# A change to a kernel

A Trainium2 kernel in Tile for eight cores. Each change is traced through the code before it is run; then its result is given, and at the end why.

## The inputs

From the reference program:

~~~python
kernel_name = 'mk_sandwich_d1_jaxref_r2_cc0a2e'
_drawn_inputs = setup_float32
def setup_float32(seed: int=0):
    np.random.seed(seed)
    _w = jnp.asarray
    def _L0_attn_setup():
        import jax, jax.numpy as jnp
        import numpy as np
        B, S, D = (8, 1024, 512)
        key = jax.random.key(0)
        x = jax.random.normal(key, (B, S, D), dtype=jnp.float32)
        return {'x': x}
    _L0_attn_in = _L0_attn_setup()
    def _L0_ffn_setup():
        import jax, jax.numpy as jnp
        import numpy as np
        NUM_EXPERTS = 8
        TOP_K = 2
        D_MODEL = 512
        EXPERT_CAP = 256
        B, S = (4, 1024)
        key = jax.random.key(0)
        ks = jax.random.split(key, 4)
        scale = 1.0 / np.sqrt(D_MODEL)
        x = jax.random.normal(ks[0], (B, S, D_MODEL), dtype=jnp.float32)
        gate_w = jax.random.normal(ks[1], (D_MODEL, NUM_EXPERTS), dtype=jnp.float32) * scale
        w1 = jax.random.normal(ks[2], (NUM_EXPERTS, D_MODEL, EXPERT_CAP), dtype=jnp.float32) * scale
        b1 = jnp.zeros((NUM_EXPERTS, EXPERT_CAP), dtype=jnp.float32)
        w2 = jax.random.normal(ks[3], (NUM_EXPERTS, EXPERT_CAP, D_MODEL), dtype=jnp.float32) * (1.0 / np.sqrt(EXPERT_CAP))
        b2 = jnp.zeros((NUM_EXPERTS, D_MODEL), dtype=jnp.float32)
        return {'x': x, 'gate_w': gate_w, 'w1': w1, 'b1': b1, 'w2': w2, 'b2': b2}
    _L0_ffn_in = _L0_ffn_setup()
    _d = {'L0_attn_x': _L0_attn_in['x'], 'L0_ffn_gate_w': _L0_ffn_in['gate_w'], 'L0_ffn_w1': _L0_ffn_in['w1'], 'L0_ffn_b1': _L0_ffn_in['b1'], 'L0_ffn_w2': _L0_ffn_in['w2'], 'L0_ffn_b2': _L0_ffn_in['b2']}
    _x0 = _d['L0_attn_x']
    _d['L0_attn_x'] = jax.random.normal(jax.random.fold_in(jax.random.key(0), 1), (8, 1024, 512), dtype=_x0.dtype)
    del _x0
    return _d
def setup_float32(seed=0):
    import zlib
    import numpy as np
    out = dict(_drawn_inputs(seed))
    spreads = {'L0_ffn_b1': (0.0, 0.1), 'L0_ffn_b2': (0.0, 0.1)}
    factors = {}
    for name, (base, spread) in spreads.items():
        noise = np.random.default_rng([zlib.crc32(name.encode()), seed]).standard_normal(out[name].shape)
        drawn = base * np.exp(spread * noise) if base else spread * noise
        out[name] = jnp.asarray(drawn.astype(out[name].dtype))
    for name, factor in factors.items():
        out[name] = (out[name] * factor).astype(out[name].dtype)
    return out
def setup_inputs():
    return {k: jnp.asarray(v).astype(jnp.bfloat16) for k, v in setup_float32(0).items()}
~~~

## The kernel

This version passes the check below.

~~~python
import contextlib
import concourse.bass as bass
from concourse import mybir
from concourse.libnrt import (
    PhysicalAddress,
    get_dma_mask_from_physical,
    logical_to_physical_core_id,
)
from concourse.masks import make_identity
ACT = mybir.ActivationFunctionType
ALU = mybir.AluOpType
AX = mybir.AxisListType
ET = mybir.EngineType
BF = mybir.dt.bfloat16
F32 = mybir.dt.float32
I32 = mybir.dt.int32
U32 = mybir.dt.uint32
EPS = 1e-5
NE = 8
D = 512
NT = 8
def input_shard_spec():
    return {"L0_attn_x": (("core_a", "core_b", "hbm"), None, None)}
def kernel(tc, ins, outs):
    nc = tc.nc
    x, gw = ins["L0_attn_x"], ins["L0_ffn_gate_w"]
    w1, b1, w2, b2 = ins["L0_ffn_w1"], ins["L0_ffn_b1"], ins["L0_ffn_w2"], ins["L0_ffn_b2"]
    out = outs[0]
    V, A, G, T, S = nc.vector, nc.scalar, nc.gpsimd, nc.tensor, nc.sync
    groups = [[0, 1], [2, 3, 4], [5, 6, 7]]
    onchip = (0, 2)
    group_of = {i: n for n, g in enumerate(groups) for i in g}
    CAP = [128 * len(g) for g in groups]
    with (
        tc.tile_pool(name="const", bufs=1) as cp,
        tc.tile_pool(name="big", bufs=1) as bp,
        tc.tile_pool(name="work", bufs=3) as wp,
        tc.tile_pool(name="small", bufs=4) as sp,
        tc.tile_pool(name="dram", bufs=1, space=bass.MemoryType.DRAM) as dp,
        tc.psum_pool(name="ps1", bufs=1) as ps1,
        contextlib.ExitStack() as pools,
    ):
        recv = bp.tile([128, 7, NT, D], BF, name="recv")
        xs = bp.tile([128, NT, D], BF, name="xs")
        gws = cp.tile([128, 4, NE], BF, name="gws")
        b1s = cp.tile([128, NE, 2], BF, name="b1s")
        w1s = bp.tile([128, NE * 1024], BF, name="w1s")
        w2s = bp.tile([128, NE * 1024], BF, name="w2s")
        b2B = bp.tile([128, NE * D], BF, name="b2B")
        xg = [dp.tile([NE * c, D], BF, name=f"xg{g}") for g, c in enumerate(CAP)]
        yg = [dp.tile([NE * c, D], BF, name=f"yg{g}") for g, c in enumerate(CAP)]
        zt = cp.tile([128, D], BF, name="zt")
        G.memset(zt[:], 0.0)
        for t in range(NT):
            S.dma_start(out=xs[:, t, :], in_=x[0, t * 128:(t + 1) * 128, :])
        with nc.allow_non_contiguous_dma("small weights"):
            S.dma_start(out=gws[:], in_=gw.rearrange("(k p) e -> p k e", p=128))
            S.dma_start(out=b1s[:], in_=b1.rearrange("e (c p) -> p e c", p=128))
        x1 = bp.tile([128, NT, D], F32, name="x1")
        xT = x1[:, 0:4].rearrange("p a b -> p (a b)").bitcast(BF).rearrange("p (k t) -> p k t", k=4)
        for h in range(2):
            S.dma_start_transpose(out=xT[:, :, h * 512:(h + 1) * 512], in_=x[0, h * 512:(h + 1) * 512, :])
        def zero(g):
            S.dma_start(out=xg[g][0:1024, :].rearrange("(p r) d -> p r d", p=128),
                        in_=zt[:].unsqueeze(1).to_broadcast([128, 8, D]))
        for g in range(3):
            zero(g)
        for e in range(NE):
            S.dma_start(out=w1s[:, e * 1024:(e + 1) * 1024].rearrange("p (k h) -> p k h", k=4),
                        in_=w1[e].rearrange("(k p) h -> p k h", p=128))
        for e in range(NE):
            S.dma_start(out=w2s[:, e * 1024:(e + 1) * 1024].rearrange("p (c d) -> p c d", c=2),
                        in_=w2[e].rearrange("(c p) d -> p c d", p=128))
        S.dma_start(out=b2B[:], in_=b2[:, :].flatten().partition_broadcast(128))
        ident = cp.tile([128, 128], BF, name="ident")
        make_identity(nc, ident[:])
        neg_half = cp.tile([128, 8], F32, name="neg_half")
        G.memset(neg_half[:], -0.5)
        ones_b = cp.tile([128, 128], BF, name="ones_b")
        G.memset(ones_b[:], 1.0)
        xnT = bp.tile([128, 4, 1024], BF, name="xnT")
        P = bp.tile([128, NT, 1024], BF, name="P")
        vhi = bp.tile([128, NT, D], BF, name="vhi")
        xth = xnT[:].rearrange("p k (a b) -> p (k a) b", a=2)
        ob = vhi
        mv0 = cp.tile([128, NT, 2], F32, name="mv0")
        r0 = cp.tile([128, NT], F32, name="r0")
        nb0 = cp.tile([128, NT], F32, name="nb0")
        xG = cp.tile([128, NT, NE], F32, name="xG")
        vG = cp.tile([128, NT, 2, NE], BF, name="vG")
        banks = [ps1.tile([128, 512], F32, name=f"bank{i}") for i in range(2)]
        turns = {"t": 0, "m": 0, "s": 0, "c": 0}
        def tp_turn(bank=None):
            turns["t"] += 1
            b = bank if bank is not None else turns["t"] % 2
            o = turns["t"] // 2 % 2 * 256 if bank is None else 0
            v = banks[b][:, o:o + 256]
            return v.bitcast(BF).rearrange("p (k c) -> p k c", k=4)
        def h_turn():
            turns["m"] += 1
            o = turns["m"] // 2 % 2 * 256
            return banks[turns["m"] % 2][:, o:o + 256].rearrange("p (a b) -> p a b", b=128)
        def m_turn(n, w, bank=None):
            if bank is not None:
                turns["c"] += 1
                o = 256 + turns["c"] % 8 * 32
                return banks[bank][:, o:o + n * w].rearrange("p (a b) -> p a b", b=w)
            turns["s"] += 1
            o = turns["s"] // 2 % 8 * 64
            return banks[turns["s"] % 2][:, o:o + n * w].rearrange("p (a b) -> p a b", b=w)
        def stats(mv, src):
            st = sp.tile([128, 6], F32, name="st")
            V.bn_stats(st[:], src)
            V.bn_aggr(mv, st[:])
        def norm_pair(t0):
            p2 = slice(t0, t0 + 2)
            V.scalar_tensor_tensor(nb0[:, p2], mv0[:, p2, 0], -1.0, r0[:, p2], ALU.mult, ALU.mult)
            for t in (t0, t0 + 1):
                xn = wp.tile([128, D], BF, name="xn")
                if t % 2 == 0:
                    V.tensor_scalar(xn[:], xs[:, t, :], mv0[:, t, 0:1], r0[:, t:t + 1], ALU.subtract, ALU.mult)
                else:
                    A.activation(xn[:], xs[:, t, :], ACT.Identity, bias=nb0[:, t:t + 1], scale=r0[:, t:t + 1])
                tp = tp_turn()
                for k in range(4):
                    T.transpose(tp[:, k, :], xn[:, k * 128:(k + 1) * 128], ident[:])
                A.copy(xnT[:, :, t * 128:(t + 1) * 128], tp)
        with tc.manual_schedule(engines={ET.DVE}):
            for t0 in range(0, NT, 2):
                for t in (t0, t0 + 1):
                    stats(mv0[:, t, :], xs[:, t, :])
                ve = sp.tile([128, 2], F32, name="ve")
                G.tensor_scalar(ve[:], mv0[:, t0:t0 + 2, 1], EPS, None, ALU.add)
                G.tensor_tensor(r0[:, t0:t0 + 2], ve[:], neg_half[:, 0:2], ALU.pow)
                if t0 >= 2:
                    norm_pair(t0 - 2)
            norm_pair(NT - 2)
        upper = cp.tile([128, 128], BF, name="upper")
        G.affine_select(upper[:], ones_b[:], pattern=[[1, 128]], compare_op=ALU.is_gt, fill=0.0,
                        base=0, channel_multiplier=-1)
        iota8 = cp.tile([128, NE], F32, name="iota8")
        G.iota(iota8[:], pattern=[[1, NE]], base=0, channel_multiplier=0,
               allow_small_or_imprecise_dtypes=True)
        row = cp.tile([128, 1], F32, name="row")
        G.iota(row[:], pattern=[[1, 1]], base=-128, channel_multiplier=1, allow_small_or_imprecise_dtypes=True)
        b1f = cp.tile([128, NE * 2], F32, name="b1f")
        G.tensor_copy(b1f[:], b1s[:].rearrange("p e c -> p (e c)"))
        gmp = m_turn(1, NE)[:, 0]
        for k in range(4):
            T.matmul(gmp, lhsT=ones_b[:], rhs=gws[:, k, :], start=(k == 0), stop=(k == 3))
        gm = cp.tile([128, NE], F32, name="gm")
        V.tensor_scalar(gm[:], gmp, 1.0 / D, None, ALU.mult)
        gc = cp.tile([128, 4, NE], F32, name="gc")
        V.tensor_tensor(gc[:], gws[:], gm[:].unsqueeze(1).to_broadcast([128, 4, NE]), ALU.subtract)
        gcb = cp.tile([128, 4, 2, NE], BF, name="gcb")
        V.tensor_copy(gcb[:, :, 0, :], gc[:])
        V.tensor_tensor(gcb[:, :, 1, :], gc[:], gcb[:, :, 0, :], ALU.subtract)
        scores_pool = contextlib.ExitStack()
        ps2 = scores_pool.enter_context(tc.psum_pool(name="ps2", bufs=3))
        for j in range(NT):
            s = ps2.tile([128, 2, 512], F32, name="s")
            mh = sp.tile([128, 2], F32, name="mh")
            for h in range(2):
                for k in range(4):
                    T.matmul(s[:, h, :], lhsT=xnT[:, k, j * 128:(j + 1) * 128],
                             rhs=xnT[:, k, h * 512:(h + 1) * 512], start=(k == 0), stop=(k == 3))
                V.reduce_max(mh[:, h:h + 1], s[:, h, :], axis=AX.X, negate=True)
            nm = sp.tile([128, 1], F32, name="nm")
            V.tensor_tensor(nm[:], mh[:, 0:1], mh[:, 1:2], ALU.min)
            sm = sp.tile([128, 1], F32, name="sm")
            A.activation(P[:, j, :], s[:].rearrange("p a b -> p (a b)"), ACT.Exp, bias=nm[:], accum_out=sm[:])
            a = sp.tile([128, 1], F32, name="a")
            V.reciprocal(a[:], sm[:])
            V.tensor_mul(a[:], a[:], r0[:, j:j + 1])
            eng = G if j < 5 else V
            eng.tensor_scalar(vhi[:, j, :], xs[:, j, :], mv0[:, j, 0:1], a[:], ALU.subtract, ALU.mult)
            xgp = m_turn(1, NE)[:, 0]
            for k in range(4):
                for hl in range(2):
                    T.matmul(xgp, lhsT=xT[:, k, j * 128:(j + 1) * 128], rhs=gcb[:, k, hl, :],
                             start=(k == 0 and hl == 0), stop=(k == 3 and hl == 1))
            V.tensor_copy(xG[:, j, :], xgp)
            vg = sp.tile([128, NE], F32, name="vg")
            V.tensor_scalar(vg[:], xG[:, j, :], a[:], None, ALU.mult)
            V.tensor_copy(vG[:, j, 0, :], vg[:])
            V.tensor_tensor(vG[:, j, 1, :], vg[:], vG[:, j, 0, :], ALU.subtract)
        scores_pool.close()
        ps3 = pools.enter_context(tc.psum_pool(name="ps3", bufs=5))
        banks.append(pools.enter_context(tc.psum_pool(name="ps4", bufs=1)).tile([128, 512], F32, name="bank2"))
        nmx = cp.tile([128, NT], F32, name="nmx")
        V.tensor_scalar(nmx[:], mv0[:, :, 0], -1.0, None, ALU.mult)
        tws = cp.tile([128, NT], F32, name="tws")
        tw2 = cp.tile([128, NT], F32, name="tw2")
        xslot = cp.tile([128, NT, 2], U32, name="xslot")
        pos = cp.tile([128, NT, 2], F32, name="pos")
        idf = cp.tile([128, NT, 2], F32, name="idf")
        selb = cp.tile([128, NT, NE], BF, name="selb")
        val = cp.tile([128, NT, NE], BF, name="val")
        oh = cp.tile([128, NT, 2, NE], BF, name="oh")
        mxs = cp.tile([128, NT, 8], F32, name="mxs")
        r2s = cp.tile([128, NT], F32, name="r2s")
        ctx = {}
        def context_mm(i0, j_outer=False):
            c = [ps3.tile([128, D], F32, name="c") for _ in range(2)]
            m = m_turn(2, NE)
            def gate(q):
                sl = slice((i0 + q) * 128, (i0 + q + 1) * 128)
                for j in range(NT):
                    for hl in range(2):
                        T.matmul(m[:, q, :], lhsT=P[:, j, sl], rhs=vG[:, j, hl, :],
                                 start=(j == 0 and hl == 0), stop=(j == NT - 1 and hl == 1))
            def main(q, j):
                sl = slice((i0 + q) * 128, (i0 + q + 1) * 128)
                T.matmul(c[q][:], lhsT=P[:, j, sl], rhs=vhi[:, j, :], start=(j == 0), stop=(j == NT - 1))
            if j_outer:
                for j in range(NT):
                    main(0, j)
                    main(1, j)
                gate(0)
                gate(1)
            else:
                for q in range(2):
                    for j in range(NT):
                        main(q, j)
                    gate(q)
            ctx[i0] = [c, m, sp.tile([128, 2], F32, name="vc"), sp.tile([128, 2], F32, name="rc"),
                       sp.tile([128, 2], F32, name="ss"), sp.tile([128, 2], F32, name="nbc")]
        def context_v(i0, q):
            c, m, vc, r, ss, nb = ctx[i0]
            sq = wp.tile([128, D], BF, name="sq", bufs=2)
            A.activation(sq[:], c[q][:], ACT.Square, accum_out=vc[:, q:q + 1])
        def context_r(i0):
            c, m, vc, r, ss, nb = ctx[i0]
            G.tensor_scalar(vc[:], vc[:], 1.0 / D, EPS, ALU.mult, ALU.add)
            G.tensor_tensor(r[:], vc[:], neg_half[:, 0:2], ALU.pow)
            if i0 == 6:
                mS = sp.tile([128, 2, NE], F32, name="mS", bufs=1)
                A.copy(mS[:], m)
                ctx[i0][1] = mS
        def context_x(i0):
            c, m, vc, r, ss, nb = ctx[i0]
            for q in range(2):
                i = i0 + q
                V.scalar_tensor_tensor(x1[:, i, :], c[q][:], r[:, q:q + 1], xs[:, i, :], ALU.mult, ALU.add)
                sq = wp.tile([128, D], BF, name="sq", bufs=2)
                A.activation(sq[:], x1[:, i, :], ACT.Square, bias=nmx[:, i:i + 1], accum_out=ss[:, q:q + 1])
        def context_r2(i0):
            c, m, vc, r, ss, nb = ctx[i0]
            p2 = slice(i0, i0 + 2)
            G.tensor_scalar(ss[:], ss[:], 1.0 / D, EPS, ALU.mult, ALU.add)
            r2 = r2s[:, p2]
            G.tensor_tensor(r2, ss[:], neg_half[:, 0:2], ALU.pow)
            G.tensor_tensor(nb[:], nmx[:, p2], r2, ALU.mult)
        def context_n(i0):
            nb = ctx[i0][5]
            for q in range(2):
                A.activation(xth[:, i0 + q, :], x1[:, i0 + q, :], ACT.Identity, bias=nb[:, q:q + 1],
                             scale=r2s[:, i0 + q:i0 + q + 1])
        def context_g(i0):
            c, m, vc, r, ss, nb = ctx[i0]
            p2 = slice(i0, i0 + 2)
            lg = sp.tile([128, 2, NE], F32, name="lg")
            ix = sp.tile([128, 2, 8], U32, name="ix")
            for q in range(2):
                V.scalar_tensor_tensor(lg[:, q, :], m[:, q, :], r[:, q:q + 1], xG[:, i0 + q, :], ALU.mult, ALU.add)
            for q in range(2):
                V.max(mxs[:, i0 + q, :], lg[:, q, :])
            for q in range(2):
                V.max_index(ix[:, q, :], mxs[:, i0 + q, :], lg[:, q, :])
            V.tensor_copy(idf[:, p2], ix[:, :, 0:2])
            o = oh[:, p2]
            V.tensor_tensor(o.rearrange("p a b e -> p (a b) e"), iota8[:].unsqueeze(1).to_broadcast([128, 4, NE]),
                            idf[:, p2].rearrange("p a b -> p (a b)").unsqueeze(2).to_broadcast([128, 4, NE]),
                            ALU.is_equal)
            V.tensor_tensor(selb[:, p2, :], o[:, :, 0, :], o[:, :, 1, :], ALU.add)
        pres = {}
        def count_before(tiles):
            pre = m_turn(len(tiles), NE, 2)
            for q, i in enumerate(tiles):
                g = groups[group_of[i]]
                T.matmul(pre[:, q, :], lhsT=upper[:], rhs=selb[:, i, :], start=True, stop=(i == g[0]))
                for u in g[:g.index(i)]:
                    T.matmul(pre[:, q, :], lhsT=ones_b[:], rhs=selb[:, u, :], start=False, stop=(u == i - 1))
            pres[tiles[0]] = pre
        def slots(tiles):
            n, i0, pre = len(tiles), tiles[0], pres.pop(tiles[0])
            pt = slice(i0, i0 + n)
            V.scalar_tensor_tensor(val[:, pt], selb[:, pt], -128.0, pre, ALU.mult, ALU.add)
            pr = sp.tile([128, 2, 2, NE], F32, name="pr")
            for k in range(2):
                V.tensor_tensor(pr[:, 0:n, k, :], oh[:, pt, k, :], pre, ALU.mult)
            V.reduce_sum(pos[:, pt].rearrange("p a b -> p (a b)"),
                         pr[:, 0:n].rearrange("p a b e -> p (a b) e"), axis=AX.X)
            pi = sp.tile([128, 2, 2], I32, name="pi")
            V.tensor_copy(pi[:, 0:n], pos[:, pt])
            xf = sp.tile([128, 2, 2], F32, name="xf")
            V.scalar_tensor_tensor(xf[:, 0:n], idf[:, pt], 128.0, pos[:, pt], ALU.mult, ALU.add)
            V.tensor_scalar(pi[:, 0:n], pi[:, 0:n], 7, None, ALU.arith_shift_right)
            V.scalar_tensor_tensor(xslot[:, pt], pi[:, 0:n], 896.0, xf[:, 0:n], ALU.mult, ALU.add)
        scat = [[] for _ in groups]
        def scatter(i):
            gi = group_of[i]
            for k in range(2):
                ins_ = G.indirect_dma_start(
                    out=xg[gi][:, :], out_offset=bass.IndirectOffsetOnAxis(ap=xslot[:, i, k:k + 1], axis=0),
                    in_=xth[:, i, :], in_offset=None)
                for prev in scat[gi]:
                    tc.declare_no_dep(ins_.ins, prev.ins, reason="scatters write disjoint rows")
                scat[gi].append(ins_)
        dmx = cp.tile([128, NT, 8], F32, name="dmx")
        es = cp.tile([128, NT, 8], F32, name="es")
        def gate_probs(t0, t1):
            n = t1 - t0
            d = dmx[:, t0:t1]
            V.tensor_tensor(d, mxs[:, t0:t1], mxs[:, t0:t1, 0:1].to_broadcast([128, n, 8]), ALU.subtract)
            V.tensor_tensor(d, d, r2s[:, t0:t1].unsqueeze(2).to_broadcast([128, n, 8]), ALU.mult)
            A.activation(d, d, ACT.Tanh, scale=0.5)
            e = es[:, t0:t1]
            V.tensor_scalar(e, d, -1.0, 1.0, ALU.mult, ALU.add)
            V.reciprocal(e, e)
            V.scalar_tensor_tensor(e, d, 1.0, e, ALU.add, ALU.mult)
        def token_weights(t0, t1):
            se = sp.tile([128, NT], F32, name="se", bufs=1)
            V.reduce_sum(se[:, t0:t1], es[:, t0:t1], axis=AX.X)
            V.reciprocal(se[:, t0:t1], se[:, t0:t1])
            V.tensor_add(tws[:, t0:t1], es[:, t0:t1, 0], es[:, t0:t1, 1])
            V.tensor_mul(tws[:, t0:t1], tws[:, t0:t1], se[:, t0:t1])
            V.tensor_mul(tw2[:, t0:t1], tws[:, t0:t1], tws[:, t0:t1])
        state = {}
        xbs = {}
        ysbs = {}
        Pt = P[:].rearrange("p a b -> p (a b)")
        Q = 4
        xs0 = bp.tile([128, 2 * Q * D], BF, name="xs0")
        xst = [xs0[:], Pt[:, 0:2 * Q * D], Pt[:, 2 * Q * D:4 * Q * D]]
        def fetch(gi, h):
            xb = xst[gi][:, h * Q * D:(h + 1) * Q * D].rearrange("p (k t) -> p k t", k=4)
            S.dma_start_transpose(out=xb, in_=xg[gi][h * 512:(h + 1) * 512, :])
            for q in range(Q):
                xbs[gi, h * Q + q] = xb[:, :, q * 128:(q + 1) * 128]
        def stage_h(gi, b):
            xb = xbs.pop((gi, b))
            h = h_turn()
            for c2 in range(2):
                for k in range(4):
                    o = b * 1024 + k * 256 + c2 * 128
                    T.matmul(h[:, c2, :], lhsT=w1s[:, o:o + 128], rhs=xb[:, k, :], start=(k == 0), stop=(k == 3))
            hT = wp.tile([128, 2, 128], BF, name="hT")
            for c2 in range(2):
                A.activation(hT[:, c2, :], h[:, c2, :], ACT.Gelu, bias=b1f[:, b * 2 + c2:b * 2 + c2 + 1])
            state[gi, b] = hT
        def stage_y(gi, b):
            hT = state.pop((gi, b))
            q = b % 2
            y = ps3.tile([128, D], F32, name="c")
            if gi in onchip:
                ysb = yall[:, b, :]
            else:
                if q == 0:
                    ysbs[gi, b // 2] = wp.tile([128, 2, D], BF, name="ysb", bufs=2)
                ysb = ysbs[gi, b // 2][:, q, :]
            for c2 in range(2):
                o = b * 1024 + c2 * 512
                T.matmul(y[:], lhsT=hT[:, c2, :], rhs=w2s[:, o:o + 512], start=(c2 == 0), stop=(c2 == 1))
            V.tensor_tensor(ysb, y[:], b2B[:, b * 512:(b + 1) * 512], ALU.add)
            if q == 1 and gi not in onchip:
                stores.append((gi, b))
        stores = []
        yall = bp.tile([128, NE, D], BF, name="yall")
        selT = {}
        def select(i):
            bs = wp.tile([128, NE, 128], BF, name="bs", bufs=2)
            for h in range(2):
                bc = ps3.tile([128, 4, 128], F32, name="c")
                for e in range(4):
                    T.matmul(bc[:, e, :], lhsT=val[:, i, h * 4 + e:h * 4 + e + 1].to_broadcast([128, 128]),
                             rhs=ident[:], start=True, stop=True)
                A.copy(bs[:, h * 4:h * 4 + 4, :], bc[:])
            st = wp.tile([128, NE, 128], BF, name="selT")
            V.tensor_scalar(st[:], bs[:], row[:], None, ALU.is_equal)
            selT[i] = st
        def combine_pe(i):
            st = selT.pop(i)
            f = ps3.tile([128, D], F32, name="c")
            for e in range(NE):
                T.matmul(f[:], lhsT=st[:, e, :], rhs=yall[:, e, :], start=(e == 0), stop=(e == NE - 1))
            finish_a(i, f)
        def store():
            gi, b = stores.pop(0)
            A.dma_start(out=yg[gi][(b - 1) * 128:(b + 1) * 128, :].rearrange("(q p) d -> p q d", p=128),
                        in_=ysbs.pop((gi, b // 2))[:])
        fin = {}
        def finish_a(i, f):
            mv = sp.tile([128, 2], F32, name="mvf")
            stats(mv[:], f[:])
            q = sp.tile([128, 1], F32, name="q")
            V.tensor_scalar(q[:], mv[:, 1:2], tw2[:, i:i + 1], EPS, ALU.mult, ALU.add)
            rr = sp.tile([128, 1], F32, name="rr")
            G.tensor_tensor(rr[:], q[:], neg_half[:, 0:1], ALU.pow)
            G.tensor_tensor(rr[:], rr[:], tws[:, i:i + 1], ALU.mult)
            fin[i] = f, mv, rr
        def finish_b(i):
            f, mv, rr = fin.pop(i)
            cc = sp.tile([128, 1], F32, name="cc")
            V.tensor_tensor(cc[:], mv[:, 0:1], rr[:], ALU.mult)
            g = wp.tile([128, D], F32, name="g", bufs=1)
            V.tensor_scalar(g[:], f[:], rr[:], cc[:], ALU.mult, ALU.subtract)
            V.tensor_tensor(ob[:, i, :], g[:], x1[:, i, :], ALU.add)
        gathered = {}
        def gather(i):
            gi = group_of[i]
            ys = []
            for k in range(2):
                yk = wp.tile([128, D], BF, name=f"y{k}")
                G.indirect_dma_start(
                    out=yk[:], out_offset=None, in_=yg[gi][:, :],
                    in_offset=bass.IndirectOffsetOnAxis(ap=xslot[:, i, k:k + 1], axis=0))
                ys.append(yk)
            gathered[i] = ys
        def combine(i):
            ys = gathered.pop(i)
            f = wp.tile([128, D], BF, name="f", bufs=2)
            V.tensor_add(f[:], ys[0][:], ys[1][:])
            finish_a(i, f)
        started = []
        def root_of(arm):
            rank = arm.logical % 8
            return rank, logical_to_physical_core_id(arm.logical - rank, arm.node_id_4, trn_type="TRN2")
        def enter():
            cc = stack.enter_context(
                tc.collective(replica_groups=[list(range(8))], shared_outs=[recv[:]], sems=NT))
            started.append(cc)
        def send(tiles):
            cc = started[0]
            for arm in tc.SwitchCoreId([ET.Pool], n=128):
                rank, root = root_of(arm)
                if rank == 0 and len(started) == 1:
                    cc.wait_entry_barrier(synchronizes=[recv[:]])
                elif rank:
                    pa = PhysicalAddress.from_phys(root, node_id=arm.node_id_4)
                    for t in tiles:
                        cc.remote_dma(recv[:, rank - 1, t, :], ob[:, t, :], remote_sem=cc.sems[t],
                                      pid=pa.pnc, routing_id=pa.rid,
                                      dma_engine_mask=get_dma_mask_from_physical(arm.pa.phys, root))
            started.append(1)
        def collect(tiles):
            cc = started[0]
            for arm in tc.SwitchCoreId([ET.Pool, ET.SP], n=128):
                rank, root = root_of(arm)
                if rank == 0:
                    inc = 0
                    for r in range(1, 8):
                        ph = logical_to_physical_core_id(arm.logical + r, arm.node_id_4, trn_type="TRN2")
                        inc += bin(get_dma_mask_from_physical(ph, root)).count("1")
                    for t in tiles:
                        S.dma_start(out=out[0, t * 128:(t + 1) * 128, :], in_=ob[:, t, :])
                        cc.wait_inc(cc.sems[t], inc, acquire=[recv[:, :, t, :]])
                        S.dma_start(
                            out=out[1:8, t * 128:(t + 1) * 128, :].rearrange("r p d -> p r d"),
                            in_=recv[:, :, t, :])
        items = [(g, b) for g in range(len(groups)) for b in range(NE)]
        N = len(items)
        def do(*calls):
            return [(lambda f=f, a=a: f(*a)) for f, *a in calls]
        hooks = {1: do((context_n, 4), (scatter, 4), (scatter, 5), (context_g, 6)),
                 2: do((context_x, 6), (fetch, 1, 0), (fetch, 1, 1)),
                 4: do((context_r2, 6)),
                 5: do((count_before, [6, 7]), (slots, [6, 7]), (context_n, 6), (scatter, 6), (scatter, 7)),
                 6: do((gate_probs, 0, 8), (token_weights, 0, 8)),
                 7: do((select, 0)),
                 8: do((select, 1), (fetch, 2, 0), (fetch, 2, 1)),
                 10: do((combine_pe, 0)),
                 11: do((combine_pe, 1)),
                 13: do((finish_b, 0)),
                 14: do((finish_b, 1)),
                 16: do((enter,), (send, [0]), (send, [1]), (collect, [0])),
                 18: do((gather, 2), (gather, 3), (gather, 4), (collect, [1])),
                 19: do((select, 5)),
                 20: do((select, 6)),
                 21: do((select, 7)),
                 N: do((combine, 2)),
                 N + 1: do((combine, 3), (finish_b, 2), (send, [2]))}
        with contextlib.ExitStack() as stack:
            stack.enter_context(tc.manual_schedule(engines={ET.PE, ET.Pool, ET.SP, ET.DVE, ET.Activation}))
            context_mm(0, True)
            context_v(0, 0)
            context_v(0, 1)
            context_r(0)
            context_g(0)
            context_mm(2)
            context_v(2, 0)
            context_x(0)
            context_v(2, 1)
            count_before([0, 1])
            slots([0, 1])
            context_r2(0)
            context_r(2)
            context_n(0)
            scatter(0)
            scatter(1)
            fetch(0, 0)
            fetch(0, 1)
            context_g(2)
            context_mm(4)
            context_v(4, 0)
            context_x(2)
            context_v(4, 1)
            count_before([2, 3])
            slots([2, 3])
            context_r2(2)
            context_r(4)
            context_n(2)
            scatter(2)
            scatter(3)
            context_g(4)
            context_mm(6)
            context_v(6, 0)
            context_x(4)
            context_v(6, 1)
            count_before([4, 5])
            slots([4, 5])
            context_r2(4)
            context_r(6)
            for n in range(N + 2):
                if n < N:
                    stage_h(*items[n])
                if 1 <= n <= N:
                    stage_y(*items[n - 1])
                if NE + 3 <= n < 2 * NE + 3 and n % 2 == 1:
                    store()
                for h in hooks.get(n, ()):
                    h()
            combine_pe(5)
            collect([2])
            finish_b(3)
            send([3])
            combine(4)
            combine_pe(6)
            finish_b(5)
            send([5])
            finish_b(4)
            send([4])
            combine_pe(7)
            finish_b(6)
            send([6])
            finish_b(7)
            send([7])
            for i in (3, 5, 4, 6, 7):
                collect([i])
~~~

## The check

Each version is built for the chip and then run in the instruction-level simulator with its race detector on. The run must end, and the outputs must be finite and agree with the reference within bounds. A version can fail by a data race, a semaphore race, a deadlock, NaN or inf, wrong values, a read of memory that it has not written, or a refusal by the build. The simulator fills memory that was never written with NaN and refuses most reads of bytes that still belong to an earlier tile. Tile gives a tile its slot at its first write; tiles of one tag take their slots in the order in which the code first writes them, while other ready work may be reordered; a deadlock over slots is found when the kernel is built. The race detector takes semaphore waits and drains, with what follows from them, as order. Queue order serves between TensorE's matmuls and transposes, except in the row-tile case below; on another engine it does not order a compute instruction's write after an earlier compute instruction's read, whatever the distance. It also counts as data races, when nothing orders them, two engines on one PSUM bank and 32-partition quadrant, reads included; two matmuls from different row tiles of one tiling mode into one bank and quadrant; and two Pool instructions in which different Q7 cores both read or both write the same 16 partitions, the cores being counted from each operand's start partition. A wait on an engine's compute instruction covers its earlier compute instructions. Most reads of SBUF or PSUM bytes last written under another tensor's name are refused, padding included.

## Change 1, to the kernel above

~~~diff
--- before.py
+++ after.py
@@ -16,6 +16,7 @@
 I32 = mybir.dt.int32
 U32 = mybir.dt.uint32
 EPS = 1e-5
+LIMIT = 128
 NE = 8
 D = 512
 NT = 8
@@ -116,7 +117,7 @@
             p2 = slice(t0, t0 + 2)
             V.scalar_tensor_tensor(nb0[:, p2], mv0[:, p2, 0], -1.0, r0[:, p2], ALU.mult, ALU.mult)
             for t in (t0, t0 + 1):
-                xn = wp.tile([128, D], BF, name="xn")
+                xn = wp.tile([128, D], BF, name="y0")
                 if t % 2 == 0:
                     V.tensor_scalar(xn[:], xs[:, t, :], mv0[:, t, 0:1], r0[:, t:t + 1], ALU.subtract, ALU.mult)
                 else:
@@ -389,6 +390,59 @@
             gi, b = stores.pop(0)
             A.dma_start(out=yg[gi][(b - 1) * 128:(b + 1) * 128, :].rearrange("(q p) d -> p q d", p=128),
                         in_=ysbs.pop((gi, b // 2))[:])
+        over = {}
+        def count_all(gi):
+            cnt = m_turn(1, NE, 2)
+            g = groups[gi]
+            for u in g:
+                T.matmul(cnt[:, 0, :], lhsT=ones_b[:], rhs=selb[:, u, :], start=(u == g[0]), stop=(u == g[-1]))
+            top = sp.tile([128, 1], F32, name="top")
+            V.reduce_max(top[:], cnt[:, 0, :], axis=AX.X)
+            ti = cp.tile([128, 1], I32, name=f"top{gi}")
+            V.tensor_copy(ti[:], top[:])
+            over[gi] = ti
+        def load_all(gi):
+            _, vals = nc.values_load_multi_w_load_instructions(
+                over[gi][0:1, 0:1], engines=[ET.PE, ET.Activation, ET.DVE, ET.Pool], min_val=0, max_val=1024,
+                skip_runtime_bounds_check_because="a count of at most 384")
+            over[gi] = vals[0]
+        def mend(gi):
+            with tc.If(over[gi] > LIMIT):
+                for i in groups[gi]:
+                    dense_ffn(i)
+        def dense_ffn(i):
+            lo = banks[2][:, 0:256]
+            hi = banks[2][:, 256:512]
+            tp = lo.bitcast(BF).rearrange("p (k c) -> p k c", k=4)
+            for k in range(4):
+                T.transpose(tp[:, k, :], xth[:, i, k * 128:(k + 1) * 128], ident[:])
+            xd = cp.tile([128, 4, 128], BF, name=f"xd{i}", tag="xd")
+            V.tensor_copy(xd[:], tp)
+            sf = sp.tile([128, NE], F32, name="sf", bufs=1)
+            V.tensor_copy(sf[:], selb[:, i, :])
+            facc = wp.tile([128, D], F32, name="g", bufs=1)
+            V.memset(facc[:], 0.0)
+            for e in range(NE):
+                h = lo.rearrange("p (a b) -> p a b", b=128)
+                for c2 in range(2):
+                    for k in range(4):
+                        o = e * 1024 + k * 256 + c2 * 128
+                        T.matmul(h[:, c2, :], lhsT=w1s[:, o:o + 128], rhs=xd[:, k, :],
+                                 start=(k == 0), stop=(k == 3))
+                hT = cp.tile([128, 2, 128], BF, name="hd", tag="hd")
+                for c2 in range(2):
+                    A.activation(hT[:, c2, :], h[:, c2, :], ACT.Gelu, bias=b1f[:, e * 2 + c2:e * 2 + c2 + 1])
+                T.matmul(hi[:, 0:128], lhsT=selb[:, i, e:e + 1].to_broadcast([128, 128]), rhs=ident[:],
+                         start=True, stop=True)
+                V.tensor_tensor(hT[:], hT[:], hi[:, 0:128].unsqueeze(1).to_broadcast([128, 2, 128]), ALU.mult)
+                for q in range(2):
+                    for c2 in range(2):
+                        o = e * 1024 + c2 * 512 + q * 256
+                        T.matmul(hi, lhsT=hT[:, c2, :], rhs=w2s[:, o:o + 256], start=(c2 == 0), stop=(c2 == 1))
+                    V.tensor_tensor(facc[:, q * 256:(q + 1) * 256], facc[:, q * 256:(q + 1) * 256], hi, ALU.add)
+                V.scalar_tensor_tensor(facc[:], b2B[:, e * D:(e + 1) * D], sf[:, e:e + 1], facc[:], ALU.mult, ALU.add)
+            finish_a(i, facc)
+            finish_b(i)
         fin = {}
         def finish_a(i, f):
             mv = sp.tile([128, 2], F32, name="mvf")
@@ -403,7 +457,7 @@
             f, mv, rr = fin.pop(i)
             cc = sp.tile([128, 1], F32, name="cc")
             V.tensor_tensor(cc[:], mv[:, 0:1], rr[:], ALU.mult)
-            g = wp.tile([128, D], F32, name="g", bufs=1)
+            g = f if f.dtype == F32 else wp.tile([128, D], F32, name="g", bufs=1)
             V.tensor_scalar(g[:], f[:], rr[:], cc[:], ALU.mult, ALU.subtract)
             V.tensor_tensor(ob[:, i, :], g[:], x1[:, i, :], ALU.add)
         gathered = {}
@@ -471,15 +525,16 @@
                  8: do((select, 1), (fetch, 2, 0), (fetch, 2, 1)),
                  10: do((combine_pe, 0)),
                  11: do((combine_pe, 1)),
-                 13: do((finish_b, 0)),
-                 14: do((finish_b, 1)),
+                 9: do((count_all, 0), (count_all, 1), (count_all, 2), (load_all, 0)),
+                 13: do((finish_b, 0), (load_all, 1)),
+                 14: do((finish_b, 1), (load_all, 2)),
+                 15: do((mend, 0)),
                  16: do((enter,), (send, [0]), (send, [1]), (collect, [0])),
                  18: do((gather, 2), (gather, 3), (gather, 4), (collect, [1])),
                  19: do((select, 5)),
                  20: do((select, 6)),
                  21: do((select, 7)),
-                 N: do((combine, 2)),
-                 N + 1: do((combine, 3), (finish_b, 2), (send, [2]))}
+                 }
         with contextlib.ExitStack() as stack:
             stack.enter_context(tc.manual_schedule(engines={ET.PE, ET.Pool, ET.SP, ET.DVE, ET.Activation}))
             context_mm(0, True)
@@ -531,19 +586,25 @@
                 for h in hooks.get(n, ()):
                     h()
             combine_pe(5)
+            combine(2)
+            combine_pe(6)
+            combine(3)
+            finish_b(2)
+            combine_pe(7)
+            combine(4)
+            finish_b(3)
+            finish_b(4)
+            mend(1)
+            send([2])
+            send([3])
+            send([4])
             collect([2])
-            finish_b(3)
-            send([3])
-            combine(4)
-            combine_pe(6)
             finish_b(5)
+            finish_b(6)
+            finish_b(7)
+            mend(2)
             send([5])
-            finish_b(4)
-            send([4])
-            combine_pe(7)
-            finish_b(6)
             send([6])
-            finish_b(7)
             send([7])
-            for i in (3, 5, 4, 6, 7):
+            for i in range(3, 8):
                 collect([i])
~~~

### Trace

1. Hunks in order.
- `LIMIT = 128` is a host constant.
- `xn` takes `name="y0"`, so it shares tag y0 of `wp` (bufs=3) with the gathers.
- New functions `count_all`, `load_all`, `mend` and `dense_ffn` touch PSUM bank 2, `top`, `top{gi}`, `xd`, `hd`, `sf`, the tag g, and registers on PE, Activation, DVE and Pool.
- `finish_b` reuses `f` as `g` when `f` is F32.
- The hooks gain entries at 9, 13, 14 and 15 and lose those at N and N + 1.
- The tail is reordered: `combine_pe(5)`, `combine(2)`, `combine_pe(6)`, `combine(3)`, `finish_b(2)`, `combine_pe(7)`, `combine(4)`, `finish_b(3)`, `finish_b(4)`, `mend(1)`, sends, then `finish_b(5..7)`, `mend(2)`, sends and collects.

2. Tag y0. Both shapes are `[128, D]` BF. The eight `xn` tiles are written and read in `norm_pair`, long before `gather(2)`. Gathers 2, 3 and 4 then take three y0 slots, which is exactly bufs=3, and their readers are the three combines. Dropping the xn tag frees 3 × 1024 bytes per partition. The additions are `xd` at 1024, `hd` at 512, and small padded tiles (`sf`, four `top`, three `top{gi}`). The growth is about nil, so no space sum is needed.

3. `count_all` at hook 9. Does `selb` exist for every tile by then? `context_g(6)` runs at hook 1, so all eight are written. `m_turn(1, NE, 2)` gives a bank 2 offset of at least 256 with 8 columns. `count_before([6, 7])` was read by `slots` at hook 5, and the tile dependencies cover the bank. All partitions of `cnt` hold the same sum, because `lhsT=ones_b`. `over[gi][0:1, 0:1]` is therefore a proper int32 count written by `V.tensor_copy(ti[:], top[:])`. `reduce_max` reads PSUM on DVE, which is legal.

4. `mend`. The registers are loaded for PE, Activation, DVE and Pool. `dense_ffn` issues transposes and matmuls (PE), copies and adds (DVE), Gelu (Activation) and the two Pool operations of `finish_a`. SP issues nothing inside the block. How the builder branches SP is not printed. `load_all(0)` at hook 9 precedes `mend(0)` at hook 15, and loads 1 and 2 precede their uses.

5. `dense_ffn` operands. `tp` is 4 × 128 BF, or 1024 bytes, which is the `lo` half of bank 2. `xd` is written before `h` overwrites `lo`. The two halves of `h` share a bank with `hi`, and each group closes before the next one opens there: c2=0 runs k=0..3, then c2=1, then the broadcast, then the two q groups. A later `first_mm` clears bits but not data, as the Trainium skill's PSUM page states, so finished sums stay readable. Every DVE operation has at most one PSUM input. `facc` is cleared before it is added to. `hd` has one slot, and each e reads and rewrites it in order.

6. `finish_b` in place. For `combine_pe` tiles `f` is an F32 PSUM tile. `V.tensor_scalar(g[:], f[:], ...)` then writes 4-byte elements to PSUM, which the Trainium skill's PSUM page allows for VectorE. The following add reads one PSUM operand and `x1` from SBUF. The elementwise overwrite uses identical addresses, and PSUM operands rule out the two-port mode. For `combine` tiles `f` is BF, so tag g is still taken. This closes.

7. Slots in the reordered tail. Which tiles live from `finish_a` to `finish_b`? They are `f`, `mv` (`sp.tile([128, 2], F32, name="mvf")`) and `rr`. `sp` is made with `bufs=4`, and neither tile overrides it. `fin[i] = f, mv, rr` keeps them until `V.tensor_tensor(cc[:], mv[:, 0:1], rr[:], ALU.mult)` and the scale that reads `rr`.

Start of the tail: tiles 0 and 1 were finished at hooks 13 and 14, and `mend(0)` closes its own pairs, so no mvf is live.
- `combine_pe(5)`: live {5}.
- `combine(2)`: {5, 2}.
- `combine_pe(6)`: {5, 2, 6}.
- `combine(3)`: {5, 2, 6, 3}, all four slots taken.
- `finish_b(2)`: {5, 6, 3}.
- `combine_pe(7)`: {5, 6, 3, 7}, four again.
- `combine(4)`: `stats(mv[:], f[:])` needs a fifth mvf.

8. Can one of the four be released before that write? Tile 3's last readers are in `finish_b(3)`, the very next call after `combine(4)`. Tiles 5, 6 and 7 are read in `finish_b(5..7)`, after `mend(1)`. All these readers are DVE instructions. The enclosing `tc.manual_schedule(engines={ET.PE, ET.Pool, ET.SP, ET.DVE, ET.Activation})` keeps DVE in code order, so `finish_b(3)` cannot move ahead of `V.bn_aggr(mv, st[:])` of tile 4. The write waits for a slot that only a later instruction on the same queue would release. That is a cycle, and it holds even when any free slot may be chosen. `rr` meets the same count of five against four, on Pool writing and DVE reading.

9. Was the old order within bounds? It was `combine(2)`, `combine(3)`, `finish_b(2)`, `combine_pe(5)`, `finish_b(3)`, `combine(4)`, `combine_pe(6)`, `finish_b(5)`. Its live sets were {2}, {2,3}, {3}, {3,5}, {5}, {5,4}, {5,4,6}, so at most three. The four buffers served then and do not now.

10. Other tags in the tail. `f` of `wp` has bufs=2: tiles 2 and 3, then `finish_b(2)` frees one before `combine(4)`. This fits. Tag c of `ps3` holds 5, 6 and 7, three of five. Tag g holds one at a time, and `facc` comes after `finish_b(4)`. `q` and `cc` are consumed at once.

11. Sends and collects. `send` is called with [0] first, so the entry barrier wait stays there, and each `ob` tile is written before its send. All eight `collect` calls remain: 0, 1, 2, then 3 to 7. No wait is lost.

12. Weighing. The certain fault is the fifth live `mvf` at `combine(4)` with four slots under a fixed DVE order, and it follows from static program order whether or not the conditional is taken. A refusal of the conditional or of the register load by the builder is possible, but nothing printed shows it. The forecast is a slot deadlock found when the kernel is built.

Verdict before the run: it deadlocks (chance of passing: 5 in 100).

### Result

The version deadlocked.

~~~text
concourse.bass_interp.DeadlockException: Deadlock detected!
Tile mvf_2386 (needed by I-2389, InstBNStatsAggregate from kernel.py::115) is waiting for a slot of tag 'mvf' (without tag= or offset=, a tile's tag is its name) of pool 'small' (bufs=4); all of that tag's slots are held by mvf_2312, mvf_2341, mvf_2352, mvf_2375.
If the tiles on a line above must be live at the same time, raise bufs= for their tag or give some of them another tag.
Core 0, ins I-2391, InstTensorScalarPtr from kernel.py::451 deadlocked waiting for instruction I-2389, InstBNStatsAggregate from kernel.py::115 to complete in instruction I-2391
Core 0, ins I-2393, InstTensorTensor from kernel.py::453 deadlocked waiting for instruction I-2391, InstTensorScalarPtr from kernel.py::451 to complete in instruction I-2393
Core 0, ins I-2394, InstTensorTensor from kernel.py::454 deadlocked waiting for instruction I-2393, InstTensorTensor from kernel.py::453 to complete in instruction I-2394
Core 0, ins I-2396, InstTensorTensor from kernel.py::459 deadlocked waiting for instruction I-2391, InstTensorScalarPtr from kernel.py::451 to start in instruction I-2396
Core 0, ins I-2398, InstTensorScalarPtr from kernel.py::461 deadlocked waiting for instruction I-2396, InstTensorTensor from kernel.py::459 to complete in instruction I-2398
Core 0, ins I-2399, InstTensorTensor from kernel.py::462 deadlocked waiting for instruction I-2398, InstTensorScalarPtr from kernel.py::461 to complete in instruction I-2399
Core 0, ins I-2401, InstTensorTensor from kernel.py::459 deadlocked waiting for instruction I-2389, InstBNStatsAggregate from kernel.py::115 to complete in instruction I-2401
Core 0, ins I-2401, InstTensorTensor from kernel.py::459 deadlocked waiting for instruction I-2394, InstTensorTensor from kernel.py::454 to complete in instruction I-2401
Core 0, ins I-2401, InstTensorTensor from kernel.py::459 deadlocked waiting for instruction I-2396, InstTensorTensor from kernel.py::459 to start in instruction I-2401
[cut]
~~~

## Trying a fix

Steps 7 and 8 found this fault. `mvf_2386`, needed by DVE instruction I-2389 at `combine(4)`, finds all four slots held by tiles 5, 6, 3 and 7. The repair must run `finish_b(3)` before tile 4's first `mvf` write; that needs no fifth buffer.

~~~diff
--- before.py
+++ after.py
@@ -592,6 +592,6 @@
             finish_b(2)
             combine_pe(7)
+            finish_b(3)
             combine(4)
-            finish_b(3)
             finish_b(4)
             mend(1)
~~~

With `finish_b(3)` first, the live set falls to {5, 6, 7}, and tile 4 takes the fourth slot. `finish_b(4)` frees it, so each `dense_ffn` in `mend(1)` also finds one free slot. The `f` tag stays within two, and no space is added. The count is exactly four, with no margin. The conditional blocks and register loads have not yet been run to the end, so a second fault could still show there. Chance of passing: 77 in 100.

The patched version deadlocked.

~~~text
concourse.bass_interp.DeadlockException: Deadlock detected!
Tile mvf_2576 (needed by I-2405, BassTileConditionalBlock from kernel.py::410) is waiting for a slot of tag 'mvf' (without tag= or offset=, a tile's tag is its name) of pool 'small' (bufs=4); only 3 of that tag's slots are held (by mvf_2312, mvf_2341, mvf_2375), but this control-flow block can't start until as many are free as its body uses.
If the tiles on a line above must be live at the same time, raise bufs= for their tag or give some of them another tag.
Core 0, ins I-2955, BassTileSwitchBlock from kernel.py::489 deadlocked waiting for instruction I-2588, InstTensorTensor from kernel.py::462 to complete in instruction I-2955
Core 0, ins I-2955, BassTileSwitchBlock from kernel.py::489 deadlocked waiting for instruction I-2405, BassTileConditionalBlock from kernel.py::410 to start in instruction I-2955
[cut]
~~~

### A second try, on top of the first

The first fault is gone; another one that it hid now shows. The conditional I-2405, likely `mend(1)`, is refused with three `mvf` slots held and one free, because a control-flow block cannot start until as many slots are free as its body uses. The forecast of the first try counted one tile at a time. `for i in groups[gi]` traces `dense_ffn` for 2, 3 and 4, each writing `mvf` and `rr`, so the body may use up to three slots of each tag. Tiles 5, 6 and 7 keep theirs until `finish_b(5)` to `finish_b(7)`, which the reordered tail puts after `mend(1)`. The DVE order is fixed, so nothing frees them earlier. At least three free slots are wanted. Moving those three calls ahead of `mend(1)` frees all four; more buffers would need six.

~~~diff
--- before.py
+++ after.py
@@ -595,4 +595,7 @@
             combine(4)
             finish_b(4)
+            finish_b(5)
+            finish_b(6)
+            finish_b(7)
             mend(1)
             send([2])
@@ -600,7 +603,4 @@
             send([4])
             collect([2])
-            finish_b(5)
-            finish_b(6)
-            finish_b(7)
             mend(2)
             send([5])
~~~

No `mvf` or `rr` is live when `mend(1)` starts, so four slots face a body of three tiles. `mend(0)` and `mend(2)` also start with none held. Tiles 5, 6 and 7 scale in place in PSUM, so tag `g` with its single buffer is free after `finish_b(4)`. `mend(1)` writes only `ob` of tiles 2, 3 and 4, so the earlier `finish_b` calls lose nothing. Tags with one buffer written repeatedly inside a block, such as `hd`, remain the main risk. Chance of passing: 82 in 100.

The patched version passed the check.

The run confirms both rules: one `finish_b` before the fifth open pair, and free slots before `mend(1)`. It was not run on a chip. The patch cures the fault and keeps the mends, but `mend(1)` and the sends of tiles 2, 3 and 4 now follow `finish_b(5)` to `finish_b(7)`. The first cause's "must run `finish_b(3)`" is too strong, as a fifth buffer would also free that write. "At least three free slots" and "six" are guesses; the first try's message shows only that a single free slot is not enough for `mend(1)`.

## Why change 1 failed

Two rules decide the case, both stated by the messages. A tag holds at most `bufs` live tiles, and a control-flow block cannot start until as many slots are free as its body uses.

`finish_a` and `finish_b` also stand in the first kernel. There at most three pairs were open at once, and no control-flow block wrote `mvf`: the switch blocks of the sends open no such tile.

Under change 1 the tail opens pairs past four buffers, and then also keeps those of 5, 6 and 7 open across `mend(1)`. The second fault was there from the start, hidden behind the first. Waiting cannot help in either case, since the releasing `finish_b` calls come later on the DVE, whose order is fixed.

With tiles 5, 6 and 7 closed before `mend(1)`, the block starts with all four slots free.

On a chip. The build stops while the instructions are being ordered, so no program exists and nothing reaches a chip.

The trace in hindsight. The forecast was right. Steps 7 and 8 decided it, with five live `mvf` tiles against four slots and `combine(4)` ahead of `finish_b(3)` on the DVE. Step 9's recount of the old order, at most three, holds.

Step 8 gives tag `rr` the same count, but that tag alone would not close a cycle. Pool writes it, and `finish_b(3)` on the DVE needs only the earlier `rr` of tile 3, so Pool would merely wait.

The trace did not ask how many slots `mend(1)` needs at its start while 5, 6 and 7 are open, and the first try hit that. Steps 4 and 12 left the conditional and the register load open; the patched version keeps both, so the build accepts them. Step 6 left out `facc`, an F32 tile in SBUF, which `finish_b` also overwrites in place.

To carry over. When a change reorders calls that open a tile in one function and last read it in another, list the open tiles after every call and compare the largest count with the tag's `bufs`, taking releases in code order on a manually scheduled engine. At a control-flow block, add all the slots that its body uses to those that other tiles hold when it starts.
